# Reworked prologue of the fused DLRM tower: first id load, order of one-hot building and table splitting, first-step transposes folded into the step body, gather waits

A Trainium2 kernel in raw Bass, reviewed for correctness before it was run.

## The reference

~~~python
import numpy as np
import jax
import jax.numpy as jnp
def _softmax(x, axis=-1):
    return jax.nn.softmax(x, axis=axis)
def _gelu(x):
    return jax.nn.gelu(x, approximate=True)
def _silu(x):
    return jax.nn.silu(x)
def _sigmoid(x):
    return jax.nn.sigmoid(x)
def _layernorm(x, axis=-1, eps=1e-05):
    m = jnp.mean(x, axis=axis, keepdims=True)
    v = jnp.var(x, axis=axis, keepdims=True)
    return (x - m) / jnp.sqrt(v + eps)
def _scatter_add(tgt, idx, src, axis=0):
    return tgt.at[idx].add(src)
def _segment_sum(src, seg, n):
    return jax.ops.segment_sum(src, seg, n)
kernel_name = 'mk_dlrm_tower_d1_rec_r8_49f18b'
def setup_inputs(seed: int=0):
    np.random.seed(seed)
    _w = jnp.asarray
    def _rec_inputs():
        import jax
        import jax.numpy as jnp
        _tk = jax.random.key(seed)
        ids = jnp.stack([jax.random.randint(jax.random.fold_in(_tk, 200 + f), (2048,), 0, v, jnp.int32) for f, v in enumerate([125000, 12500, 1250, 1250, 1250, 1000, 1000, 12500, 12500, 1250, 12500, 1250, 1000, 12500, 1000, 12500, 12500, 1250, 12500, 1250, 1000, 1000, 1250, 1000, 1250, 1250])], axis=1)
        tbl_0 = 0.05 * jax.random.normal(jax.random.fold_in(_tk, 500 + 0), (125000, 128), jnp.float32)
        tbl_1 = 0.05 * jax.random.normal(jax.random.fold_in(_tk, 500 + 1), (12500, 128), jnp.float32)
        tbl_2 = 0.05 * jax.random.normal(jax.random.fold_in(_tk, 500 + 2), (1250, 128), jnp.float32)
        tbl_3 = 0.05 * jax.random.normal(jax.random.fold_in(_tk, 500 + 3), (1250, 128), jnp.float32)
        tbl_4 = 0.05 * jax.random.normal(jax.random.fold_in(_tk, 500 + 4), (1250, 128), jnp.float32)
        tbl_5 = 0.05 * jax.random.normal(jax.random.fold_in(_tk, 500 + 5), (1000, 128), jnp.float32)
        tbl_6 = 0.05 * jax.random.normal(jax.random.fold_in(_tk, 500 + 6), (1000, 128), jnp.float32)
        tbl_7 = 0.05 * jax.random.normal(jax.random.fold_in(_tk, 500 + 7), (12500, 128), jnp.float32)
        tbl_8 = 0.05 * jax.random.normal(jax.random.fold_in(_tk, 500 + 8), (12500, 128), jnp.float32)
        tbl_9 = 0.05 * jax.random.normal(jax.random.fold_in(_tk, 500 + 9), (1250, 128), jnp.float32)
        tbl_10 = 0.05 * jax.random.normal(jax.random.fold_in(_tk, 500 + 10), (12500, 128), jnp.float32)
        tbl_11 = 0.05 * jax.random.normal(jax.random.fold_in(_tk, 500 + 11), (1250, 128), jnp.float32)
        tbl_12 = 0.05 * jax.random.normal(jax.random.fold_in(_tk, 500 + 12), (1000, 128), jnp.float32)
        tbl_13 = 0.05 * jax.random.normal(jax.random.fold_in(_tk, 500 + 13), (12500, 128), jnp.float32)
        tbl_14 = 0.05 * jax.random.normal(jax.random.fold_in(_tk, 500 + 14), (1000, 128), jnp.float32)
        tbl_15 = 0.05 * jax.random.normal(jax.random.fold_in(_tk, 500 + 15), (12500, 128), jnp.float32)
        tbl_16 = 0.05 * jax.random.normal(jax.random.fold_in(_tk, 500 + 16), (12500, 128), jnp.float32)
        tbl_17 = 0.05 * jax.random.normal(jax.random.fold_in(_tk, 500 + 17), (1250, 128), jnp.float32)
        tbl_18 = 0.05 * jax.random.normal(jax.random.fold_in(_tk, 500 + 18), (12500, 128), jnp.float32)
        tbl_19 = 0.05 * jax.random.normal(jax.random.fold_in(_tk, 500 + 19), (1250, 128), jnp.float32)
        tbl_20 = 0.05 * jax.random.normal(jax.random.fold_in(_tk, 500 + 20), (1000, 128), jnp.float32)
        tbl_21 = 0.05 * jax.random.normal(jax.random.fold_in(_tk, 500 + 21), (1000, 128), jnp.float32)
        tbl_22 = 0.05 * jax.random.normal(jax.random.fold_in(_tk, 500 + 22), (1250, 128), jnp.float32)
        tbl_23 = 0.05 * jax.random.normal(jax.random.fold_in(_tk, 500 + 23), (1000, 128), jnp.float32)
        tbl_24 = 0.05 * jax.random.normal(jax.random.fold_in(_tk, 500 + 24), (1250, 128), jnp.float32)
        tbl_25 = 0.05 * jax.random.normal(jax.random.fold_in(_tk, 500 + 25), (1250, 128), jnp.float32)
        _rk = jax.random.fold_in(_tk, 7)
        r_dense_features = -0.000520686 + 1.00062 * jax.random.normal(jax.random.fold_in(_rk, 101), (2048, 128), jnp.float32)
        W_top1 = 0.0405887 * jax.random.normal(jax.random.fold_in(_tk, 801), (607, 512), jnp.float32)
        W_top2 = 0.0441942 * jax.random.normal(jax.random.fold_in(_tk, 802), (512, 256), jnp.float32)
        W_top3 = 0.0625 * jax.random.normal(jax.random.fold_in(_tk, 803), (256, 1), jnp.float32)
        b_top1 = jnp.zeros((512,), jnp.float32)
        b_top2 = jnp.zeros((256,), jnp.float32)
        return (r_dense_features, ids, tbl_0, tbl_1, tbl_2, tbl_3, tbl_4, tbl_5, tbl_6, tbl_7, tbl_8, tbl_9, tbl_10, tbl_11, tbl_12, tbl_13, tbl_14, tbl_15, tbl_16, tbl_17, tbl_18, tbl_19, tbl_20, tbl_21, tbl_22, tbl_23, tbl_24, tbl_25, W_top1, b_top1, W_top2, b_top2, W_top3)
    r_dense_features, ids, tbl_0, tbl_1, tbl_2, tbl_3, tbl_4, tbl_5, tbl_6, tbl_7, tbl_8, tbl_9, tbl_10, tbl_11, tbl_12, tbl_13, tbl_14, tbl_15, tbl_16, tbl_17, tbl_18, tbl_19, tbl_20, tbl_21, tbl_22, tbl_23, tbl_24, tbl_25, W_top1, b_top1, W_top2, b_top2, W_top3 = _rec_inputs()
    def _L0_rec_setup():
        import jax, jax.numpy as jnp
        import numpy as np
        F = 26
        N = F + 1
        _TRIU_I, _TRIU_J = np.triu_indices(N, k=1)
        key = jax.random.key(seed)
        k1, k2 = jax.random.split(key)
        B, D = (2048, 128)
        dense_features = jax.random.normal(k1, (B, D), dtype=jnp.float32)
        sparse_features = jax.random.normal(k2, (B, F, D), dtype=jnp.float32)
        return {'dense_features': dense_features, 'sparse_features': sparse_features}
    _L0_rec_all = _L0_rec_setup()
    _L0_rec_in = {k: v for k, v in _L0_rec_all.items() if k in ()}
    del _L0_rec_all
    return {'r_dense_features': r_dense_features, 'ids': ids, 'tbl_0': tbl_0, 'tbl_1': tbl_1, 'tbl_2': tbl_2, 'tbl_3': tbl_3, 'tbl_4': tbl_4, 'tbl_5': tbl_5, 'tbl_6': tbl_6, 'tbl_7': tbl_7, 'tbl_8': tbl_8, 'tbl_9': tbl_9, 'tbl_10': tbl_10, 'tbl_11': tbl_11, 'tbl_12': tbl_12, 'tbl_13': tbl_13, 'tbl_14': tbl_14, 'tbl_15': tbl_15, 'tbl_16': tbl_16, 'tbl_17': tbl_17, 'tbl_18': tbl_18, 'tbl_19': tbl_19, 'tbl_20': tbl_20, 'tbl_21': tbl_21, 'tbl_22': tbl_22, 'tbl_23': tbl_23, 'tbl_24': tbl_24, 'tbl_25': tbl_25, 'W_top1': W_top1, 'b_top1': b_top1, 'W_top2': W_top2, 'b_top2': b_top2, 'W_top3': W_top3}
def reference(r_dense_features, ids, tbl_0, tbl_1, tbl_2, tbl_3, tbl_4, tbl_5, tbl_6, tbl_7, tbl_8, tbl_9, tbl_10, tbl_11, tbl_12, tbl_13, tbl_14, tbl_15, tbl_16, tbl_17, tbl_18, tbl_19, tbl_20, tbl_21, tbl_22, tbl_23, tbl_24, tbl_25, W_top1, b_top1, W_top2, b_top2, W_top3):
    import jax
    import jax.numpy as jnp
    def _L0_rec_ref(dense_features, sparse_features):
        import jax, jax.numpy as jnp
        import numpy as np
        F = 26
        N = F + 1
        _TRIU_I, _TRIU_J = np.triu_indices(N, k=1)
        combined = jnp.concatenate([dense_features[:, None, :], sparse_features], axis=1)
        interactions = jnp.einsum('bnd,bmd->bnm', combined, combined)
        interactions_flat = interactions[:, _TRIU_I, _TRIU_J]
        return jnp.concatenate([dense_features, interactions_flat], axis=1)
    e = jnp.stack([tbl_0[ids[:, 0]], tbl_1[ids[:, 1]], tbl_2[ids[:, 2]], tbl_3[ids[:, 3]], tbl_4[ids[:, 4]], tbl_5[ids[:, 5]], tbl_6[ids[:, 6]], tbl_7[ids[:, 7]], tbl_8[ids[:, 8]], tbl_9[ids[:, 9]], tbl_10[ids[:, 10]], tbl_11[ids[:, 11]], tbl_12[ids[:, 12]], tbl_13[ids[:, 13]], tbl_14[ids[:, 14]], tbl_15[ids[:, 15]], tbl_16[ids[:, 16]], tbl_17[ids[:, 17]], tbl_18[ids[:, 18]], tbl_19[ids[:, 19]], tbl_20[ids[:, 20]], tbl_21[ids[:, 21]], tbl_22[ids[:, 22]], tbl_23[ids[:, 23]], tbl_24[ids[:, 24]], tbl_25[ids[:, 25]]], axis=1)
    z = _L0_rec_ref(r_dense_features, e)
    z = z.reshape(z.shape[0], -1)
    h = jnp.concatenate([z, r_dense_features], axis=1)
    h = jnp.maximum(h @ W_top1 + b_top1, 0.0)
    h = jnp.maximum(h @ W_top2 + b_top2, 0.0)
    y = h @ W_top3
    return y
_drawn_inputs = setup_inputs
def setup_inputs(seed=0):
    import zlib
    import numpy as np
    out = dict(_drawn_inputs(seed))
    spreads = {'b_top1': (0.0, 0.1), 'b_top2': (0.0, 0.1)}
    factors = {}
    for name, (base, spread) in spreads.items():
        noise = np.random.default_rng([zlib.crc32(name.encode()), seed]).standard_normal(out[name].shape)
        drawn = base * np.exp(spread * noise) if base else spread * noise
        out[name] = jnp.asarray(drawn.astype(out[name].dtype))
    for name, factor in factors.items():
        out[name] = (out[name] * factor).astype(out[name].dtype)
    return out
~~~

## The kernel before

This version passed the check below.

~~~python
import concourse.bass as bass
from concourse import mybir
from contextlib import ExitStack
P = 128
def rectangles(n):
    room = -(-n * (n - 1) // 2 // P) * P
    for rows in range(n, 0, -1):
        found, j1, at = [], n, 0
        while j1 > 1:
            for r in range(min(rows, j1 - 1), 0, -1):
                rest = (j1 - r) * (j1 - r - 1) // 2
                left, step = j1 - r - 1, max(r - 1, 1)
                least = (left // step) * step * (step - 1) // 2
                if at + r * (j1 - 1) + rest + least <= room:
                    break
            found.append((j1 - r, j1, at))
            at += r * (j1 - 1)
            j1 -= r
        if at <= room:
            return found, room
    raise ValueError(n)
def chunk_rows(n_rows):
    return max(r for r in range(1, P + 1) if n_rows % r == 0)
def dlrm_tower(nc, cold_ids, hot_ids, dense, cold, hot, w_dense, w_pairs, b1, w2, b2, w3, out):
    fp32, fp32r, int32 = mybir.dt.float32, mybir.dt.float32r, mybir.dt.int32
    ACT, ALU = mybir.ActivationFunctionType, mybir.AluOpType
    B, D = dense.shape
    HOT = len(hot)
    N = 1 + len(cold) + HOT
    NC = 1 + len(cold)
    H1, H2 = w2.shape[1] * P, w2.shape[2]
    M1, M2 = H1 // P, H2 // P
    TILES = B // P
    SIDES = 2
    STEPS = TILES // SIDES
    SB = SIDES * P
    RECTANGLES, PLACES = rectangles(N)
    C = PLACES // P
    Q = 4
    GROUPS = [range(q, min(q + Q, NC)) for q in range(0, NC, Q)]
    S = 32
    R = chunk_rows(hot[0].shape[0])
    CH = [t.shape[0] // R for t in hot]
    assert all(t.shape[0] % R == 0 for t in hot)
    AHEAD = 2
    OH = 3
    PER_VISIT = 512 // SB
    OH_CHUNKS = [max(CH[o::OH]) for o in range(OH)]
    LOTS = [range(h, min(h + PER_VISIT, HOT)) for h in range(0, HOT, PER_VISIT)]
    NT = 3
    VISITS = [("T", side, q) for side in range(SIDES) for q in range(len(GROUPS))] \
        + [("hot", 0, m) for m in range(len(LOTS))]
    BANK = [n % NT for n in range(SIDES * len(GROUPS))] \
        + [NT - 1 if m == len(LOTS) - 1 else m % 2 for m in range(len(LOTS))]
    per_step = [BANK.count(k) for k in range(NT)]
    before_loop = [BANK[-len(LOTS):].count(k) for k in range(NT)]
    def visit(i, what, side, q):
        n = VISITS.index((what, side, q))
        k = BANK[n]
        return k, i * per_step[k] + (before_loop[k] + BANK[:n].count(k))
    def filled(i, side, q):
        n = VISITS.index(("T", side, q))
        k = BANK[n]
        return k, i * BANK[:SIDES * len(GROUPS)].count(k) + BANK[:n + 1].count(k)
    def after_lot(m):
        banks = BANK[-len(LOTS):]
        early = [q for q in range(len(GROUPS)) if BANK[q] not in banks[-2:]]
        late = [q for q in range(len(GROUPS)) if BANK[q] in banks[-2:]]
        return {len(LOTS) - 2: early, len(LOTS) - 1: sorted(late, key=lambda q: BANK[q] == banks[-1])}.get(m, [])
    def on_scalar(q):
        return q % 2 == 0
    ctx = ExitStack()
    with ctx:
        def sb(name, shape, dt=fp32):
            return ctx.enter_context(nc.sbuf_tensor(name, shape, dt))
        def pb(name):
            return ctx.enter_context(nc.psum_tensor(name, [P, 512], fp32))
        def sem(name):
            return ctx.enter_context(nc.semaphore(name))
        idx = [sb(f"idx{s}", [P, NC - 1], int32) for s in range(SIDES)]
        rows = [sb(f"rows{s}", [P, NC, D]) for s in range(SIDES)]
        featT = [sb(f"featT{s}", [P, P * N + S]) for s in range(SIDES)]
        square_whole = sb("square", [P, S * S])
        square = square_whole[:, 0:(N - 1) * S].rearrange("p (j i) -> p j i", i=S)
        pairs = sb("pairs", [P, PLACES])
        pairsT = [sb(f"pairsT_{x}", [P, C, SB], fp32r) for x in ("high", "low")]
        denseT = [sb(f"denseT_{x}", [P, SB], fp32r) for x in ("high", "low")]
        hid1_whole = sb("hid1_whole", [P, M1, SB])
        hid1 = [sb(f"hid1_{x}", [P, M1, SB], fp32r) for x in ("high", "low")]
        hid2 = sb("hid2", [P, M2, SB])
        ident = sb("ident", [P, P])
        row_no_int = sb("row_no_int", [P, max(CH)], int32)
        row_no = sb("row_no", [P, max(CH)])
        ids_wide = sb("ids_wide", [P, HOT, SB], int32)
        onehot = [sb(f"onehot{o}", [P, OH_CHUNKS[o], SB], fp32r) for o in range(OH)]
        table = [[sb(f"table{h}_{x}", [P, CH[h], D], fp32r) for x in ("high", "low")] for h in range(HOT)]
        wd = [sb(f"wd_{x}", [P, H1], fp32r) for x in ("high", "low")]
        wp = [sb(f"wp_{x}", [P, C, H1], fp32r) for x in ("high", "low")]
        w2s = [sb(f"w2_{x}", [P, M1, H2], fp32r) for x in ("high", "low")]
        w3s = sb("w3s", [P, M2])
        b1s = sb("b1s", [P, M1])
        b2s = sb("b2s", [P, M2])
        TABLE_PLACES = 4
        widths = [max(2 * H1, M1 * H2, max(CH[k::TABLE_PLACES]) * D) for k in range(2)]
        stages = sb("stages", [P, max(sum(widths), B)])
        y_row = stages[0:1, 0:B]
        places = [stages[:, 0:widths[0]], stages[:, widths[0]:sum(widths)], hid1_whole[:, :, :].rearrange("p m b -> p (m b)"),
                  square_whole[:, :], hid2[:, :, :].rearrange("p m b -> p (m b)")]
        bankT = [pb(f"bankT{k}") for k in range(NT)]
        gram = ctx.enter_context(nc.psum_tensor("gram", [P, S, S], fp32))
        bankZ = pb("bankZ")
        bankH = [pb(f"bankH{k}") for k in range(2)]
        idx_loaded = [sem(f"idx_loaded{s}") for s in range(SIDES)]
        gathers_begun = sem("gathers_begun")
        dense_loaded = [sem(f"dense_loaded{s}") for s in range(SIDES)]
        rows_loaded = [[sem(f"rows_loaded{s}_{q}") for q in range(len(GROUPS))] for s in range(SIDES)]
        bankT_full = [sem(f"bankT_full{k}") for k in range(NT)]
        bankT_free = [sem(f"bankT_free{k}") for k in range(NT)]
        ident_zero = sem("ident_zero")
        ident_ready = sem("ident_ready")
        row_no_counted = sem("row_no_counted")
        row_no_ready = sem("row_no_ready")
        slack_ready = sem("slack_ready")
        small_loaded = sem("small_loaded")
        staged = [sem(f"staged{k}") for k in range(len(places))]
        wd_summed = sem("wd_summed")
        high_ready = sem("high_ready")
        split_ready = sem("split_ready")
        ids_wide_loaded = sem("ids_wide_loaded")
        onehot_ready = sem("onehot_ready")
        onehot_used = sem("onehot_used")
        gram_full = sem("gram_full")
        square_ready = sem("square_ready")
        pairs_ready = sem("pairs_ready")
        bankZ_full = sem("bankZ_full")
        pairsT_high_ready = sem("pairsT_high_ready")
        pairsT_ready = sem("pairsT_ready")
        dense_high_ready = sem("dense_high_ready")
        denseT_ready = sem("denseT_ready")
        bankH_full = [sem(f"bankH_full{k}") for k in range(2)]
        hid1_full = sem("hid1_full")
        hid1_high_ready = sem("hid1_high_ready")
        hid1_ready = sem("hid1_ready")
        hid2_ready = sem("hid2_ready")
        y_taken = sem("y_taken")
        y_stored = sem("y_stored")
        ids_t = cold_ids.rearrange("(t p) f -> t p f", p=P)
        dense_t = dense.rearrange("(t p) d -> t p d", p=P)
        def tables_part(h):
            cd = CH[h] * D
            return (hot[h].rearrange("(c p) d -> p c d", p=R), h % TABLE_PLACES,
                    places[h % TABLE_PLACES][0:R, 0:cd].rearrange("p (c d) -> p c d", d=D),
                    [table[h][x][0:R, :, :] for x in range(2)])
        def weights_part(source, place, parts, inner):
            blocks = source.shape[1]
            return (source, place, places[place][:, 0:blocks * inner].rearrange("p (c h) -> p c h", h=inner), parts)
        half = (C + 1) // 2
        SPLITS = [tables_part(h) for h in range(HOT)] + [
            weights_part(w_pairs[:, 0:half, :], 0, [wp[x][:, 0:half, :] for x in range(2)], H1),
            weights_part(w_pairs[:, half:C, :], 4, [wp[x][:, half:C, :] for x in range(2)], H1),
            weights_part(w2, 1, [w2s[x][:, :, :] for x in range(2)], H2),
            weights_part(w_dense, 2, [wd[x][:, :] for x in range(2)], H1)]
        WHOLES = len(SPLITS)
        wd_whole = SPLITS[-1][2]
        def user_of_place(n):
            before = [m for m in range(n) if SPLITS[m][1] == SPLITS[n][1]]
            return len(before) + 1, before[-1] if before else None
        block = ctx.enter_context(nc.Block())
        def by_sample(side):
            return featT[side][:, 0:P * N].rearrange("p (b n) -> p b n", n=N)
        def hidden1_at(m):
            return bankH[m // 2][:, (m % 2) * SB:(m % 2 + 1) * SB]
        def last_hidden1_bank(m):
            return (*bankH, *bankT)[m]
        def last_hidden1_at(m):
            return last_hidden1_bank(m)[:, 0:SB]
        def hidden2_at(m):
            return bankH[0][:, m * SB:(m + 1) * SB]
        def last_hidden2_at(m):
            return (bankH[0], bankZ)[m][:, 0:SB]
        def wait(eng, semaphore, value):
            if not isinstance(value, int) or value > 0:
                eng.wait_ge(semaphore, value)
        @block.sync
        def _(sp):
            def load_ids(i, side):
                t = i * SIDES + side
                sp.dma_start(idx[side][:, :], ids_t[bass.ds(t, 1), :, :].rearrange("a p f -> p (a f)"))\
                  .then_inc(idx_loaded[side], 16)
            def load_dense(i, side):
                t = i * SIDES + side
                sp.dma_start(rows[side][:, 0, :], dense_t[bass.ds(t, 1), :, :].rearrange("a p d -> p (a d)"))\
                  .then_inc(dense_loaded[side], 16)
            def load_ids_wide(i):
                sp.dma_start(ids_wide[:, :, :], hot_ids[:, bass.ds(i * SB, SB)].partition_broadcast(P))\
                  .then_inc(ids_wide_loaded, 16)
            def load_whole(n):
                source, place, view, _ = SPLITS[n]
                _, previous = user_of_place(n)
                if previous is not None:
                    sp.wait_ge(split_ready, previous + 1)
                sp.dma_start(view, source).then_inc(staged[place], 16)
            load_ids(0, 0)
            load_whole(0)
            load_dense(0, 0)
            load_ids_wide(0)
            load_whole(1)
            load_ids(0, 1)
            load_dense(0, 1)
            for n in range(2, WHOLES):
                load_whole(n)
            for dst, src in ((w3s[:, :], w3), (b1s[:, :], b1), (b2s[:, :], b2)):
                sp.dma_start(dst, src).then_inc(small_loaded, 16)
            with sp.Fori(0, STEPS - 1) as i:
                sp.wait_ge(onehot_ready, (i + 1) * HOT)
                load_ids_wide(i + 1)
                for side in range(SIDES):
                    for q, group in enumerate(GROUPS):
                        gathered = len([slot for slot in group if slot])
                        sp.wait_ge(rows_loaded[side][q], i * (16 * gathered) + 16 * gathered)
                    load_ids(i + 1, side)
                    k, count = filled(i, side, 0)
                    sp.wait_ge(bankT_full[k], count)
                    load_dense(i + 1, side)
            sp.wait_ge(y_taken, STEPS + 1)
            sp.dma_start(out.rearrange("b a -> a b"), y_row[:, :]).then_inc(y_stored, 16)
            sp.wait_ge(y_stored, 16)
        @block.gpsimd
        def _(pool):
            nc.gpsimd.memset(ident[:, :], 0.0).then_inc(ident_zero, 1)
            nc.gpsimd.iota(row_no_int[:, :], [[R, max(CH)]], base=0, channel_multiplier=1).then_inc(row_no_counted, 1)
            pool.wait_ge(ident_zero, 1)
            nc.gpsimd.affine_select(out=ident[:, :], in_=ident[:, :], compare_op=ALU.not_equal, fill=1.0,
                                    base=0, pattern=[[-1, P]], channel_multiplier=1).then_inc(ident_ready, 1)
            def gather(i, side):
                for q, group in enumerate(GROUPS):
                    for slot in group:
                        if slot:
                            f = slot - 1
                            nc.gpsimd.indirect_dma_start(
                                rows[side][:, slot, :], None, cold[f][:, :],
                                bass.IndirectOffsetOnAxis(ap=idx[side][:, f:f + 1], axis=0),
                            ).then_inc(rows_loaded[side][q], 16)
            for side in range(SIDES):
                pool.wait_ge(idx_loaded[side], 16)
                gather(0, side)
            with pool.Fori(1, STEPS) as i:
                for side in range(SIDES):
                    pool.wait_ge(idx_loaded[side], i * 16 + 16)
                    for q in range(len(GROUPS) - NT, len(GROUPS)):
                        k, count = filled(i - 1, side, q)
                        pool.wait_ge(bankT_full[k], count)
                    nc.gpsimd.sem_inc(gathers_begun, 1)
                    gather(i, side)
        @block.tensor
        def _(pe):
            def hot_rows(i, m):
                k, before = visit(i, "hot", 0, m)
                wait(pe, bankT_free[k], before)
                for h in LOTS[m]:
                    pe.wait_ge(onehot_ready, (i + 1) * HOT + (h + 1))
                    o = bankT[k][:, (h - LOTS[m][0]) * SB:(h - LOTS[m][0] + 1) * SB]
                    hot1 = onehot[h % OH]
                    for c in range(CH[h]):
                        for x in range(2):
                            last = nc.tensor.matmul(o, table[h][x][0:R, c, :], hot1[0:R, c, :],
                                                    start=c == x == 0, stop=c == CH[h] - 1 and x == 1)
                    last.then_inc(onehot_used, 1)
            def transpose_group(i, side, q):
                k, before = visit(i, "T", side, q)
                gathered = len([slot for slot in GROUPS[q] if slot])
                pe.wait_ge(rows_loaded[side][q], i * (16 * gathered) + 16 * gathered)
                if q == 0:
                    pe.wait_ge(dense_loaded[side], i * 16 + 16)
                wait(pe, bankT_free[k], before)
                for n, slot in enumerate(GROUPS[q]):
                    last = nc.tensor.transpose(bankT[k][:, n * P:(n + 1) * P], rows[side][:, slot, :], ident[:, :])
                last.then_inc(bankT_full[k], 1)
            def products(i, side, part):
                if part == 0:
                    upto = VISITS.index(("T", side, len(GROUPS) - 1))
                    for k in range(NT):
                        pe.wait_ge(bankT_free[k], i * per_step[k] + (before_loop[k] + BANK[:upto + 1].count(k)))
                x = featT[side]
                for g in range(part * S // 4, (part + 1) * S // 4):
                    for a in range(P // S):
                        at = (a * S + g) * N
                        last = nc.tensor.matmul(gram[a * S:(a + 1) * S, g, 0:N - 1], x[:, at:at + S],
                                                x[:, at + 1:at + N], start=True, stop=True)
                if part == 3:
                    last.then_inc(gram_full, 1)
            def transpose_pairs(i, side):
                pe.wait_ge(pairs_ready, i * SIDES + (side + 1))
                if side:
                    pe.wait_ge(pairsT_ready, i * SIDES + side)
                for c in range(C):
                    last = nc.tensor.transpose(bankZ[:, c * P:(c + 1) * P], pairs[:, c * P:(c + 1) * P], ident[:, :])
                last.then_inc(bankZ_full, 1)
            def three_products(o, weight, value, start, stop):
                nc.tensor.matmul(o, weight[0], value[0], start=start, stop=False)
                nc.tensor.matmul(o, weight[0], value[1], start=False, stop=False)
                return nc.tensor.matmul(o, weight[1], value[0], start=False, stop=stop)
            def layer1(i, m):
                if m == 0:
                    pe.wait_ge(pairsT_ready, i * SIDES + SIDES)
                    pe.wait_ge(denseT_ready, i * SIDES + SIDES)
                if m == M1 // 2:
                    pe.wait_ge(y_taken, i + 1)
                o, w = hidden1_at(m), slice(m * P, (m + 1) * P)
                three_products(o, [wd[x][:, w] for x in range(2)], [denseT[x][:, :] for x in range(2)], True, False)
                for c in range(C):
                    last = three_products(o, [wp[x][:, c, w] for x in range(2)],
                                          [pairsT[x][:, c, :] for x in range(2)], False, c == C - 1)
                if m % 2:
                    last.then_inc(bankH_full[m // 2], 1)
            def layer1_early(i, m):
                pe.wait_ge(pairsT_ready, i * SIDES + 1)
                pe.wait_ge(denseT_ready, i * SIDES + SIDES)
                if last_hidden1_bank(m) is bankH[1]:
                    pe.wait_ge(y_taken, i + 1)
                o, w = last_hidden1_at(m), slice(m * P, (m + 1) * P)
                three_products(o, [wd[x][:, w] for x in range(2)], [denseT[x][:, :] for x in range(2)], True, False)
                for c in range(C):
                    three_products(o[:, 0:P], [wp[x][:, c, w] for x in range(2)],
                                   [pairsT[x][:, c, 0:P] for x in range(2)], False, False)
            def layer1_late(i, m):
                if m == 0:
                    pe.wait_ge(pairsT_ready, i * SIDES + SIDES)
                o, w = last_hidden1_at(m)[:, P:SB], slice(m * P, (m + 1) * P)
                for c in range(C):
                    last = three_products(o, [wp[x][:, c, w] for x in range(2)],
                                          [pairsT[x][:, c, P:SB] for x in range(2)], False, c == C - 1)
                if m % 2:
                    last.then_inc(bankH_full[m // 2], 1)
            def layer2(i, m):
                o, w = hidden2_at(m), slice(m * P, (m + 1) * P)
                for c in range(M1):
                    if m == 0 and c % 2 == 0:
                        pe.wait_ge(hid1_ready, i * 2 + (c // 2 + 1))
                    last = three_products(o, [w2s[x][:, c, w] for x in range(2)],
                                          [hid1[x][:, c, :] for x in range(2)], c == 0, c == M1 - 1)
                if m == M2 - 1:
                    last.then_inc(bankH_full[0], 1)
            def layer2_half(i, m, half):
                pe.wait_ge(hid1_ready, i * 2 + (half + 1))
                for c in (2 * half, 2 * half + 1):
                    last = three_products(last_hidden2_at(m), [w2s[x][:, c, m * P:(m + 1) * P] for x in range(2)],
                                          [hid1[x][:, c, :] for x in range(2)], c == 0, c == M1 - 1)
                if half and m == M2 - 1:
                    last.then_inc(bankH_full[0], 1)
            def layer3(i):
                pe.wait_ge(hid2_ready, i + 1)
                for c in range(M2):
                    last = nc.tensor.matmul(bankH[1][0:1, 0:SB], w3s[:, c:c + 1], hid2[:, c, :],
                                            start=c == 0, stop=c == M2 - 1)
                last.then_inc(bankH_full[1], 1)
            def step(i, first=False, last=False):
                def network(layer, *block):
                    if not first:
                        layer(i - 1, *block)
                if not first:
                    for q in range(len(GROUPS)):
                        transpose_group(i, 0, q)
                for half in range(2):
                    network(layer1, 2 * half)
                    network(layer1, 2 * half + 1)
                    products(i, 0, 2 * half)
                    products(i, 0, 2 * half + 1)
                for q in range(len(GROUPS)):
                    if last and q == len(GROUPS) - 1:
                        transpose_pairs(i, 0)
                        layer2(i - 1, 0)
                    transpose_group(i, 1, q)
                if not last:
                    transpose_pairs(i, 0)
                if not last:
                    network(layer2, 0)
                    products(i, 1, 0)
                    products(i, 1, 1)
                network(layer2, 1)
                if last:
                    products(i, 1, 0)
                    products(i, 1, 1)
                    layer1_early(i, 2)
                products(i, 1, 2)
                products(i, 1, 3)
                if last:
                    layer3(i - 1)
                    layer1_early(i, 3)
                    transpose_pairs(i, 1)
                    layer1_early(i, 0)
                    layer1_early(i, 1)
                    for m in range(M1):
                        layer1_late(i, m)
                    for half in range(2):
                        for m in range(M2):
                            layer2_half(i, m, half)
                    layer3(i)
                    return
                network(layer3)
                for m in range(len(LOTS)):
                    if m == 2:
                        transpose_pairs(i, 1)
                    hot_rows(i, m)
            for side in range(SIDES):
                pe.wait_ge(slack_ready, side + 1)
            pe.wait_ge(ident_ready, 1)
            for m in range(len(LOTS)):
                hot_rows(-1, m)
                for q in after_lot(m):
                    transpose_group(0, 0, q)
            step(0, first=True)
            pe.wait_ge(split_ready, WHOLES)
            pe.wait_ge(small_loaded, 3 * 16)
            with pe.Fori(1, STEPS - 1) as i:
                step(i)
            step(STEPS - 1, last=True)
        def copy_group(i, eng, copy, side, q):
            k, count = filled(i, side, q)
            eng.wait_ge(bankT_full[k], count)
            group = GROUPS[q]
            src = bankT[k][:, 0:len(group) * P].rearrange("p (n b) -> p n b", b=P)
            dst = by_sample(side)[:, :, group[0]:group[-1] + 1].rearrange("p b n -> p n b")
            copy(dst, src).then_inc(bankT_free[k], 1)
        @block.scalar
        def _(act):
            nc.scalar.sem_inc(y_taken, 1)
            def high(n):
                _, place, whole, parts = SPLITS[n]
                act.wait_ge(staged[place], user_of_place(n)[0] * 16)
                if n == WHOLES - 1:
                    act.wait_ge(wd_summed, 1)
                    whole = wd_whole[:, 0, :]
                nc.scalar.copy(parts[0], whole).then_inc(high_ready, 1)
            def copy_hot(i, m):
                k, _ = visit(i, "hot", 0, m)
                act.wait_ge(onehot_used, (i + 1) * HOT + (LOTS[m][-1] + 1))
                lot, first = LOTS[m], NC + LOTS[m][0]
                src = bankT[k][:, 0:len(lot) * SB].rearrange("p (n s b) -> p n s b", s=SIDES, b=P)
                for side in range(SIDES):
                    last = nc.scalar.copy(by_sample(side)[:, :, first:first + len(lot)].rearrange("p b n -> p n b"),
                                          src[:, :, side, :])
                last.then_inc(bankT_free[k], 1)
            def pairs_high(i, side):
                act.wait_ge(bankZ_full, i * SIDES + (side + 1))
                nc.scalar.copy(pairsT[0][:, :, side * P:(side + 1) * P],
                               bankZ[:, 0:C * P].rearrange("p (c b) -> p c b", b=P)).then_inc(pairsT_high_ready, 1)
            def hidden1(i, at=hidden1_at):
                for half in range(2):
                    act.wait_ge(bankH_full[half], i * 2 + 1)
                    for m in (2 * half, 2 * half + 1):
                        last = nc.scalar.activation(hid1_whole[:, m, :], at(m),
                                                    ACT.Relu, bias=b1s[:, m:m + 1])
                    last.then_inc(hid1_full, 1)
            def hidden2(i, at=hidden2_at):
                act.wait_ge(bankH_full[0], i * 2 + 2)
                for m in range(M2):
                    last = nc.scalar.activation(hid2[:, m, :], at(m),
                                                ACT.Relu, bias=b2s[:, m:m + 1])
                last.then_inc(hid2_ready, 1)
            def result(i):
                act.wait_ge(bankH_full[1], i * 2 + 2)
                nc.scalar.copy(y_row[:, bass.ds(i * SB, SB)], bankH[1][0:1, 0:SB]).then_inc(y_taken, 1)
            def weights_high():
                for n in range(HOT, WHOLES):
                    high(n)
            def step(i, first=False, last=False):
                for q in range(len(GROUPS)):
                    if on_scalar(q) and not first:
                        copy_group(i, act, nc.scalar.copy, 0, q)
                if first:
                    weights_high()
                else:
                    hidden1(i - 1)
                for q in range(len(GROUPS)):
                    copy_group(i, act, nc.scalar.copy, 1, q)
                pairs_high(i, 0)
                if not first:
                    hidden2(i - 1)
                if last:
                    result(i - 1)
                    pairs_high(i, 1)
                    return
                if not first:
                    result(i - 1)
                for m in range(len(LOTS)):
                    if m == 2:
                        pairs_high(i, 1)
                    copy_hot(i, m)
            def copy_first(m):
                copy_hot(-1, m)
                for q in after_lot(m):
                    copy_group(0, act, nc.scalar.copy, 0, q)
            for h in range(HOT):
                high(h)
                if h >= AHEAD and (h - AHEAD) % PER_VISIT == PER_VISIT - 1:
                    copy_first((h - AHEAD) // PER_VISIT)
                    copied = (h - AHEAD) // PER_VISIT + 1
            for m in range(copied, len(LOTS)):
                copy_first(m)
            act.wait_ge(small_loaded, 3 * 16)
            step(0, first=True)
            with act.Fori(1, STEPS - 1) as i:
                step(i)
            step(STEPS - 1, last=True)
            hidden1(STEPS - 1, last_hidden1_at)
            hidden2(STEPS - 1, last_hidden2_at)
            result(STEPS - 1)
        @block.vector
        def _(dve):
            def low(n):
                _, _, whole, parts = SPLITS[n]
                if n == WHOLES - 1:
                    whole = wd_whole[:, 0, :]
                dve.wait_ge(high_ready, n + 1)
                nc.vector.tensor_tensor(parts[1], whole, parts[0].bitcast(fp32), ALU.subtract)\
                  .then_inc(split_ready, 1)
            def onehots(i, h):
                if h == 0:
                    dve.wait_ge(ids_wide_loaded, i * 16 + 32)
                wait(dve, onehot_used, (i + 1) * HOT + (h - OH + 1))
                for c in range(CH[h]):
                    last = nc.vector.tensor_scalar(onehot[h % OH][0:R, c, :], ids_wide[0:R, h, :],
                                                   row_no[0:R, c:c + 1], None, ALU.is_equal)
                last.then_inc(onehot_ready, 1)
            def dense_parts_of(i, side):
                k, before = visit(i, "T", side, 0)
                dve.wait_ge(bankT_free[k], before + 1)
                source, mine = by_sample(side)[:, :, 0], slice(side * P, (side + 1) * P)
                nc.vector.tensor_copy(denseT[0][:, mine], source).then_inc(dense_high_ready, 1)
                dve.wait_ge(dense_high_ready, i * SIDES + (side + 1))
                nc.vector.tensor_tensor(denseT[1][:, mine], source, denseT[0][:, mine].bitcast(fp32),
                                        ALU.subtract).then_inc(denseT_ready, 1)
            def triangle(i, side):
                dve.wait_ge(gram_full, i * SIDES + (side + 1))
                nc.vector.transpose(square[:, :, :], gram[:, :, 0:N - 1].rearrange("p g j -> p j g"))\
                  .then_inc(square_ready, 1)
                dve.wait_ge(square_ready, i * SIDES + (side + 1))
                for j0, j1, at in RECTANGLES:
                    width = j1 - 1
                    last = nc.vector.tensor_copy(
                        pairs[:, at:at + (j1 - j0) * width].rearrange("p (j i) -> p j i", i=width),
                        square[:, j0 - 1:j1 - 1, 0:width])
                last.then_inc(pairs_ready, 1)
            def pairs_low(i, side):
                dve.wait_ge(pairsT_high_ready, i * SIDES + (side + 1))
                mine = slice(side * P, (side + 1) * P)
                nc.vector.tensor_tensor(pairsT[1][:, :, mine], bankZ[:, 0:C * P].rearrange("p (c b) -> p c b", b=P),
                                        pairsT[0][:, :, mine].bitcast(fp32), ALU.subtract).then_inc(pairsT_ready, 1)
            def split_hidden1(i):
                for half in range(2):
                    dve.wait_ge(hid1_full, i * 2 + (half + 1))
                    whole, *parts = [t[:, 2 * half:2 * half + 2, :] for t in (hid1_whole, *hid1)]
                    nc.vector.tensor_copy(parts[0], whole).then_inc(hid1_high_ready, 1)
                    dve.wait_ge(hid1_high_ready, i * 2 + (half + 1))
                    nc.vector.tensor_tensor(parts[1], whole, parts[0].bitcast(fp32), ALU.subtract)\
                      .then_inc(hid1_ready, 1)
            def weights_low():
                dve.wait_ge(staged[SPLITS[-1][1]], user_of_place(WHOLES - 1)[0] * 16)
                nc.vector.tensor_tensor(wd_whole[:, 0, :], wd_whole[:, 0, :], wd_whole[:, 1, :], ALU.add)\
                  .then_inc(wd_summed, 1)
                for n in range(HOT, WHOLES):
                    low(n)
            def step(i, first=False, last=False):
                def make(*which):
                    if not last:
                        for h in which:
                            onehots(i, h)
                if first:
                    weights_low()
                else:
                    for q in range(len(GROUPS)):
                        if not on_scalar(q):
                            copy_group(i, dve, nc.vector.tensor_copy, 0, q)
                    make(*range(OH))
                    split_hidden1(i - 1)
                triangle(i, 0)
                pairs_low(i, 0)
                dense_parts_of(i, 0)
                if first:
                    make(*range(OH))
                dense_parts_of(i, 1)
                triangle(i, 1)
                make(*range(OH, HOT))
                pairs_low(i, 1)
            for side in range(SIDES):
                nc.vector.memset(featT[side][:, P * N:P * N + S], 0.0).then_inc(slack_ready, 1)
            dve.wait_ge(row_no_counted, 1)
            nc.vector.tensor_copy(row_no[:, :], row_no_int[:, :]).then_inc(row_no_ready, 1)
            dve.wait_ge(row_no_ready, 1)
            for h in range(HOT):
                low(h)
                dve.wait_ge(split_ready, h + 1)
                onehots(-1, h)
            step(0, first=True)
            with dve.Fori(1, STEPS - 1) as i:
                step(i)
            step(STEPS - 1, last=True)
            split_hidden1(STEPS - 1)
N_TABLES = 26
N_HOT = 8
def kernel(**inputs):
    import numpy as _np
    import concourse.bacc as _bacc
    from concourse import mybir as _mybir
    from concourse.bass_utils import run_bass_kernel_spmd as _run
    dense, ids = _np.asarray(inputs["r_dense_features"]), _np.asarray(inputs["ids"])
    tables = [_np.asarray(inputs[f"tbl_{f}"]) for f in range(N_TABLES)]
    w1, w2, w3 = (_np.asarray(inputs[n]) for n in ("W_top1", "W_top2", "W_top3"))
    d, n, h1, h2 = dense.shape[1], N_TABLES + 1, w1.shape[1], w2.shape[1]
    by_size = sorted(range(N_TABLES), key=lambda f: len(tables[f]))
    hot, cold = by_size[:N_HOT], sorted(by_size[N_HOT:])
    hot.insert(1, hot.pop())
    feature = [0] + [1 + f for f in cold + hot]
    found, places = rectangles(n)
    w_pairs = _np.zeros((places, h1), w1.dtype)
    row = {}
    for i in range(n):
        for j in range(i + 1, n):
            row[i, j] = d + len(row)
    for j0, j1, at in found:
        for j in range(j0, j1):
            for i in range(j):
                pair = tuple(sorted((feature[i], feature[j])))
                w_pairs[at + (j - j0) * (j1 - 1) + i] = w1[row[pair]]
    w_pairs = w_pairs.reshape(-1, P, h1).transpose(1, 0, 2)
    w_dense = _np.stack([w1[0:d], w1[d + len(row):]], axis=1)
    arrays = {
        "cold_ids": ids[:, cold], "hot_ids": ids[:, hot].T, "dense": dense,
        **{f"tbl_{f}": tables[f] for f in range(N_TABLES)},
        "w_dense": w_dense, "w_pairs": w_pairs,
        "b1": _np.asarray(inputs["b_top1"]).reshape(-1, P).T,
        "w2": w2.reshape(-1, P, h2).transpose(1, 0, 2),
        "b2": _np.asarray(inputs["b_top2"]).reshape(-1, P).T,
        "w3": w3.reshape(-1, P).T,
    }
    nc = _bacc.Bacc("TRN2", target_bir_lowering=False, num_devices=1)
    given = {k: _np.ascontiguousarray(a) for k, a in arrays.items()}
    ap = {k: nc.dram_tensor(f"in_{k}", a.shape, _mybir.dt.from_np(a.dtype), kind="ExternalInput").ap()
          for k, a in given.items()}
    out = nc.dram_tensor("out_y", (dense.shape[0], 1), _mybir.dt.float32, kind="ExternalOutput").ap()
    dlrm_tower(nc, ap["cold_ids"], ap["hot_ids"], ap["dense"], [ap[f"tbl_{f}"] for f in cold],
               [ap[f"tbl_{f}"] for f in hot], ap["w_dense"], ap["w_pairs"],
               ap["b1"], ap["w2"], ap["b2"], ap["w3"], out)
    r = _run(nc, [{f"in_{k}": a for k, a in given.items()}], core_ids=[0])
    return r.results[0]["out_y"]
~~~

## The change

The change shortens and regularises the start of the kernel. The ids of the first hot table arrive in their own small DMA, so VectorE can build its one-hot while the table itself is still loading, and each one-hot is now built before the low half of its table is split off. TensorE waits for the split directly. The first step's side-0 transposes and copies move from the prologue into the common step body, so every step visits the banks in the same order and the gather needs to wait only for the last transpose group of its side.

~~~diff
--- before.py
+++ after.py
@@ -61,13 +61,8 @@
     def filled(i, side, q):
         n = VISITS.index(("T", side, q))
         k = BANK[n]
         return k, i * BANK[:SIDES * len(GROUPS)].count(k) + BANK[:n + 1].count(k)
-    def after_lot(m):
-        banks = BANK[-len(LOTS):]
-        early = [q for q in range(len(GROUPS)) if BANK[q] not in banks[-2:]]
-        late = [q for q in range(len(GROUPS)) if BANK[q] in banks[-2:]]
-        return {len(LOTS) - 2: early, len(LOTS) - 1: sorted(late, key=lambda q: BANK[q] == banks[-1])}.get(m, [])
     def on_scalar(q):
         return q % 2 == 0
     ctx = ExitStack()
     with ctx:
@@ -125,8 +120,9 @@
         staged = [sem(f"staged{k}") for k in range(len(places))]
         wd_summed = sem("wd_summed")
         high_ready = sem("high_ready")
         split_ready = sem("split_ready")
+        first_ids_loaded = sem("first_ids_loaded")
         ids_wide_loaded = sem("ids_wide_loaded")
         onehot_ready = sem("onehot_ready")
         onehot_used = sem("onehot_used")
         gram_full = sem("gram_full")
@@ -200,12 +196,14 @@
                 if previous is not None:
                     sp.wait_ge(split_ready, previous + 1)
                 sp.dma_start(view, source).then_inc(staged[place], 16)
             load_ids(0, 0)
+            sp.dma_start(ids_wide[:, 0:1, :], hot_ids[0:1, 0:SB].partition_broadcast(P)).then_inc(first_ids_loaded, 16)
             load_whole(0)
+            sp.dma_start(ids_wide[:, 1:HOT, :], hot_ids[1:HOT, 0:SB].partition_broadcast(P))\
+              .then_inc(ids_wide_loaded, 16)
+            load_whole(1)
             load_dense(0, 0)
-            load_ids_wide(0)
-            load_whole(1)
             load_ids(0, 1)
             load_dense(0, 1)
             for n in range(2, WHOLES):
                 load_whole(n)
@@ -246,19 +244,20 @@
                 gather(0, side)
             with pool.Fori(1, STEPS) as i:
                 for side in range(SIDES):
                     pool.wait_ge(idx_loaded[side], i * 16 + 16)
-                    for q in range(len(GROUPS) - NT, len(GROUPS)):
-                        k, count = filled(i - 1, side, q)
-                        pool.wait_ge(bankT_full[k], count)
+                    k, count = filled(i - 1, side, len(GROUPS) - 1)
+                    pool.wait_ge(bankT_full[k], count)
                     nc.gpsimd.sem_inc(gathers_begun, 1)
                     gather(i, side)
         @block.tensor
         def _(pe):
             def hot_rows(i, m):
                 k, before = visit(i, "hot", 0, m)
                 wait(pe, bankT_free[k], before)
                 for h in LOTS[m]:
+                    if isinstance(i, int) and i == -1:
+                        pe.wait_ge(split_ready, h + 1)
                     pe.wait_ge(onehot_ready, (i + 1) * HOT + (h + 1))
                     o = bankT[k][:, (h - LOTS[m][0]) * SB:(h - LOTS[m][0] + 1) * SB]
                     hot1 = onehot[h % OH]
                     for c in range(CH[h]):
@@ -357,11 +356,10 @@
             def step(i, first=False, last=False):
                 def network(layer, *block):
                     if not first:
                         layer(i - 1, *block)
-                if not first:
-                    for q in range(len(GROUPS)):
-                        transpose_group(i, 0, q)
+                for q in range(len(GROUPS)):
+                    transpose_group(i, 0, q)
                 for half in range(2):
                     network(layer1, 2 * half)
                     network(layer1, 2 * half + 1)
                     products(i, 0, 2 * half)
@@ -406,10 +404,8 @@
                 pe.wait_ge(slack_ready, side + 1)
             pe.wait_ge(ident_ready, 1)
             for m in range(len(LOTS)):
                 hot_rows(-1, m)
-                for q in after_lot(m):
-                    transpose_group(0, 0, q)
             step(0, first=True)
             pe.wait_ge(split_ready, WHOLES)
             pe.wait_ge(small_loaded, 3 * 16)
             with pe.Fori(1, STEPS - 1) as i:
@@ -465,9 +461,9 @@
                 for n in range(HOT, WHOLES):
                     high(n)
             def step(i, first=False, last=False):
                 for q in range(len(GROUPS)):
-                    if on_scalar(q) and not first:
+                    if on_scalar(q):
                         copy_group(i, act, nc.scalar.copy, 0, q)
                 if first:
                     weights_high()
                 else:
@@ -486,19 +482,15 @@
                 for m in range(len(LOTS)):
                     if m == 2:
                         pairs_high(i, 1)
                     copy_hot(i, m)
-            def copy_first(m):
-                copy_hot(-1, m)
-                for q in after_lot(m):
-                    copy_group(0, act, nc.scalar.copy, 0, q)
             for h in range(HOT):
                 high(h)
                 if h >= AHEAD and (h - AHEAD) % PER_VISIT == PER_VISIT - 1:
-                    copy_first((h - AHEAD) // PER_VISIT)
+                    copy_hot(-1, (h - AHEAD) // PER_VISIT)
                     copied = (h - AHEAD) // PER_VISIT + 1
             for m in range(copied, len(LOTS)):
-                copy_first(m)
+                copy_hot(-1, m)
             act.wait_ge(small_loaded, 3 * 16)
             step(0, first=True)
             with act.Fori(1, STEPS - 1) as i:
                 step(i)
@@ -515,10 +507,15 @@
                 dve.wait_ge(high_ready, n + 1)
                 nc.vector.tensor_tensor(parts[1], whole, parts[0].bitcast(fp32), ALU.subtract)\
                   .then_inc(split_ready, 1)
             def onehots(i, h):
-                if h == 0:
-                    dve.wait_ge(ids_wide_loaded, i * 16 + 32)
+                if not isinstance(i, int) or i >= 0:
+                    if h == 0:
+                        dve.wait_ge(ids_wide_loaded, i * 16 + 32)
+                elif h == 0:
+                    dve.wait_ge(first_ids_loaded, 16)
+                elif h == 1:
+                    dve.wait_ge(ids_wide_loaded, 16)
                 wait(dve, onehot_used, (i + 1) * HOT + (h - OH + 1))
                 for c in range(CH[h]):
                     last = nc.vector.tensor_scalar(onehot[h % OH][0:R, c, :], ids_wide[0:R, h, :],
                                                    row_no[0:R, c:c + 1], None, ALU.is_equal)
@@ -565,14 +562,14 @@
                 def make(*which):
                     if not last:
                         for h in which:
                             onehots(i, h)
+                for q in range(len(GROUPS)):
+                    if not on_scalar(q):
+                        copy_group(i, dve, nc.vector.tensor_copy, 0, q)
                 if first:
                     weights_low()
                 else:
-                    for q in range(len(GROUPS)):
-                        if not on_scalar(q):
-                            copy_group(i, dve, nc.vector.tensor_copy, 0, q)
                     make(*range(OH))
                     split_hidden1(i - 1)
                 triangle(i, 0)
                 pairs_low(i, 0)
@@ -588,11 +585,10 @@
             dve.wait_ge(row_no_counted, 1)
             nc.vector.tensor_copy(row_no[:, :], row_no_int[:, :]).then_inc(row_no_ready, 1)
             dve.wait_ge(row_no_ready, 1)
             for h in range(HOT):
+                onehots(-1, h)
                 low(h)
-                dve.wait_ge(split_ready, h + 1)
-                onehots(-1, h)
             step(0, first=True)
             with dve.Fori(1, STEPS - 1) as i:
                 step(i)
             step(STEPS - 1, last=True)
~~~

## The check

The check is the build for the chip, then a run in the instruction-level simulator with its race detector on. The run must end, and the outputs must be finite and agree with the reference within bounds. The ways it can end:

A. it passes
B. a data race: two accesses to the same memory (SBUF, PSUM or DRAM) that nothing orders, a PSUM bank conflict among them
C. a semaphore race: a wait that different increments can meet, or an increment or clear that is not ordered with a wait and can change what the wait sees
D. deadlock or hang: instructions wait on each other for ever, whether the build finds the cycle, the simulator stops, or the run times out
E. NaN or inf turns up in an output or on the way
F. wrong values: finite, but they differ from the reference by more than the check allows
G. a read of memory that was never written or still holds another tile's data, or an access out of bounds
H. the build refuses the kernel: no space, an operand or instruction that the hardware rules do not allow, or a check of the builder such as low-precision accumulation
I. the chip stops the program with an error

## The review, before the run

Constants: `STEPS`=8, five groups, four lots, `CH`=[8,10,8,…], `OH`=3, `BANK`=[0,1,2,0,1, 2,0,1,2,0, 0,1,0,2], `per_step`=[6,4,4], `before_loop`=[2,1,1].

**Least trusted: the weakened gather wait.** `gather(i, side)` overwrites every cold slot of `rows[side]`, yet Pool now waits only on `filled(i - 1, side, len(GROUPS) - 1)`.
- Side 0 waits for bank 1 at 3(i-1)+2. Side 1 waits for bank 0 at 4(i-1)+4.
- These are exactly the increments of group 4. Step 0 now transposes q=0..4 in order, so group 4 is the side's last.
- TensorE finishes in program order, so groups 0–3 have been read. With the old step-0 order (1,4,0,3,2) this one wait would not have been enough; with the new order it is.
- TensorE met all five `rows_loaded` waits before that increment, so write-after-write and the semaphore totals are also ordered.

**Table halves.** `onehot_ready` no longer implies that `low(h)` is done. `hot_rows` at i=-1 now has `pe.wait_ge(split_ready, h + 1)`. `low(h)` waits for `high_ready`, so both halves are covered. Later calls follow the prologue's wait for 8.

**ids_wide.**
- Row 0 is counted by `first_ids_loaded`, and rows 1–7 add 16 to `ids_wide_loaded`. VectorE waits for each before h=0 and h=1.
- In-loop loads bring 32, 48, …, which match `i * 16 + 32`.
- The overwrite waits for `onehot_ready >= (i + 1) * HOT`, so all reads are done.
- Shapes are [128,1,256] and [128,7,256] on both sides, and the two destinations are disjoint.

**Prologue deadlock.**
- VectorE's `onehots(-1,h)` waits for `onehot_used >= h-2`. At h=3 this needs TensorE's h=0, which needs `split_ready` 1 and `onehot_ready` 1. Both were issued earlier.
- At h=7 it needs h=4, whose bank 0 needs `copy_hot(-1,0)`. ScalarE runs that after `high(3)`, and it needs only two uses.
- `high(6)` follows `copy_hot(-1,1)`, which needs four uses, satisfied by `low(3)` and one-hot 3.
- SP's `load_whole(4..11)` needs `split_ready` of at most 7. `small_loaded` therefore arrives without step 0.

**Step 0 banks.** TensorE waits for `bankT_free` 2,1,1,3,2 for q=0..4.
- The first three are the hot copies. The 3 is ScalarE's q0 and the 2 is VectorE's q1.
- `products` waits for 4,3,2, which equals the hot plus side-0 visits. No unwritten `featT` column is read, and the slack is memset.
- `dense_parts_of` waits for bank 0 at 3 (q0) and bank 2 at 3 (side 1, q0). Both are right.

**Step 0 engine order.** ScalarE copies q=0,2,4 and then runs `weights_high`. VectorE copies q=1,3 and then runs `weights_low`, which raises `wd_summed` before the `low` calls. `high(11)` waits for `wd_summed`, and none of this depends on side-1 copies. No cycle.

**PSUM.** Each `bankT` has one reader per visit, and the next TensorE write waits for its `bankT_free`. This is the semaphore guard by bank that the Trainium skill's "PSUM — Partial Sum Buffer" page asks for. Both one-hot groups of a lot run to completion in turn, so the second `start` harms nothing.

**Staging reuse.** `load_whole` still waits for `split_ready` of the previous user. `square_whole` is reused only after `low(7)`. `hid1_whole` is rewritten only after TensorE waits for `split_ready >= WHOLES`.

**Leftovers.** `after_lot` and `copy_first` have no callers left. `load_ids_wide` is still used in the loop, and `copied` is still assigned. One more semaphore fits.

**Numerics.** The arithmetic and rounding are unchanged; only order moves.

The remaining doubt is an unforeseen builder objection to the one-row broadcast, or a detector that does not credit TensorE's order across groups. The old code already relied on that order inside a group, for example in `load_dense`.

Chances: A 90%, B 4%, C 1%, D 2%, E 0.5%, F 1%, G 0.5%, H 1%, I 0%.

Forecast: A

## The result

The version passed the check.

## Which parts matter

Each of these was run through the same check:

- the change without its part at lines 204 to 252 (from `load_whole(0)`) of the kernel before: deadlocked ("DeadlockException: Deadlock detected! / simulate(): machine quiescent with 29 timeline(s) still parked — deadlock: /   core 0 I-2225: parked on SemWait { wait: SyncWait { sync_type: semaphore, id: 138, ant_name: Some("onehot_used"), wait_mode: sem_ge_imm, wait_value: Some(2), wait_reg: None }, receive_overhead_ns: 8 }")

## Why

**Where ids reach VectorE.** The one-hot of each hot table now stands before the split of that table: `onehots(-1, h)` and then `low(h)`. The first thing VectorE needs in that loop is therefore `dve.wait_ge(first_ids_loaded, 16)`. On SP's queue the matching DMA comes straight after `load_ids(0, 0)`, with no wait in front of it, so the loop can always begin.

The run with a part left out decides how much rests there. By line count, that part holds the SP load lines and the Pool waits. The deadlock fits it also holding the new DMA into row 0, the only line that raises `first_ids_loaded`. Read so:
- VectorE stops in `onehots(-1, 0)`, which stands before `low(0)`, so `split_ready` stays 0.
- TensorE stops in `hot_rows(-1, 0)` at `pe.wait_ge(split_ready, h + 1)`.
- ScalarE passes `high(0)` to `high(3)` and then parks in `copy_hot(-1, 0)` on `onehot_used` >= 2, the wait the tool prints. VectorE computes the same value 2 at h=4, but it cannot have got there.
- SP stops at `load_whole(4)`, which needs `split_ready` >= 1.

**Where the other seven id rows stand.** `load_whole(5)` waits for `split_ready` 2, which `low(1)` gives. `low(1)` follows `onehots(-1, 1)`, which waits for `ids_wide_loaded` 16. The second id DMA stands before all of these on SP's queue. Placed after `load_whole(5)`, it would close a cycle (not run).

**Two id semaphores.** The second DMA leaves `ids_wide_loaded` at 16. The first load in SP's loop makes it 32, which matches `i * 16 + 32` at i=0. Had both prologue DMAs raised that semaphore, it would stand at 32 before the loop. The i=0 one-hots could then have used old ids (not run).

**Table halves.** The old VectorE loop waited for the split before building the one-hot, so `onehot_ready` implied that the table was split. That no longer holds, and TensorE's new wait replaces it. `low(h)` itself waits for `high_ready`, so one count covers both halves. Without the new wait, matmuls could read table halves not yet written (not run).

**One Pool wait per side.** The old first step transposed side 0 in the order 1, 4, 0, 3, 2. Step 0 now transposes q=0..4 in order, so group 4 is the last of its side in every step. The waits become bank 1 at 3(i-1)+2 and bank 0 at 4(i-1)+4. Only `transpose_group` raises `bankT_full`, so each value is exactly group 4's increment. TensorE's program order covers the earlier groups. A single wait with the old order would have let gathers overwrite rows of groups 0, 3 and 2 before they were read (not run).

**Banks in step 0.** TensorE waits for `bankT_free` values 2, 1, 1, 3, 2. The four hot copies (two of them in bank 0) give the first three, ScalarE's q=0 copy gives the 3 and VectorE's q=1 copy gives the last 2. `products` then waits for 4, 3, 2.

**Not settled.** The cut run restored the old SP order and the three Pool waits together with the missing increment, so it says nothing about those by themselves. No run left out the `split_ready` wait or kept the old step-0 order. No timing is shown, so any gain in speed is open.

## On a chip

The pass shows ordering and values in the simulator, not the speed the reordering aims at; no chip run or timing is shown. The single Pool wait leans on TensorE finishing its transposes in program order, which the Trainium skill's "TensorE: Matmul & The Clock Gate" page states for matmuls, and it describes a transpose as a matmul in transpose mode.

## The review in hindsight

The forecast of A was right. The deciding step was at "Least trusted: the weakened gather wait". The review worked out both counts, noticed that only the new step-0 order makes group 4 last, and gave the old order 1, 4, 0, 3, 2 as the reason one wait would not have been enough. It also saw that `onehot_ready` no longer implies `low(h)` and matched this with TensorE's new wait.

One gap is real, though small. The "Prologue deadlock" list starts from `onehot_used` at h=3. The first link, VectorE's wait for `first_ids_loaded` ahead of `low(0)`, is named only under "ids_wide", as a matter of counts. That section does not say that the prologues of VectorE, TensorE, ScalarE and SP hang on it, nor that the second id DMA must stand before `load_whole(5)` on SP's queue. The orders of `onehots(-1, h)`, `low(h)` and `load_whole` show both. The run with a part left out deadlocked with a prologue `onehot_used` wait parked, which fits this chain.

## What to carry to other kernels

When a producer is moved behind a new wait, trace from that wait through every engine to its increment, and check where the increment stands on its issuing queue; here the run without the load-and-wait part deadlocked the kernel. When several waits are reduced to one, confirm that the one kept belongs to the last operation in program order on every trip, the first included, and that the operations also finish in that order, which DMAs need not do. When a load is split in two, recount every later wait on its semaphore. The Trainium skill's "DMA: Bandwidth & Descriptors" page advises one semaphore per in-flight slot, because two DMAs on one semaphore can fill each other's count.
